# Group-normalised attention layers with residual updates over a batch of maps

A Trainium2 kernel in raw Bass, and a series of changes to it. Each change is traced through the code, then its result is given.

The kernel runs 18 attention windows in pairs (an opening pair, then one pair per batch of eight), followed by a third phase of eight pixel tiles per batch. In the windows TensorE forms scores and products in PSUM, ScalarE takes exponentials, GpSimd adds part of the softmax sums and computes group-norm factors, and VectorE evacuates the `RING` banks, normalises and adds residuals. SP loads the next batch into `XIN` and stores and reloads `XRES`. Middle batches run in `Fori` loops; `Tally` objects carry the semaphore counts and bank indices across the turns. Order between engines comes from counted semaphores such as `xn_ready`, `xin_in`, `ring_full`/`ring_free`, `pool_gn` and `half_done`.

## The inputs

The reference program's inputs, by name, type and shape:

~~~text
x: float32 [8, 256, 32, 32]
L0_conv_concepts: float32 [128, 32]
L0_conv_w_theta: float32 [32, 256]
L0_conv_w_phi: float32 [32, 256]
L0_conv_w_g: float32 [32, 256]
L0_conv_w_o: float32 [256, 32]
L0_conv_gamma_sa: float32 []
L0_conv_gamma_moca: float32 []
L1_conv_conv_w: float32 [10, 256]
L1_conv_conv_b: float32 [10]
L1_conv_lin1_w: float32 [40, 10]
L1_conv_lin2_w: float32 [10, 40]
L1_conv_gamma: float32 [1]
L2_conv_gn_scale: float32 [256]
L2_conv_gn_bias: float32 [256]
L2_conv_w_qkv: float32 [768, 256]
L2_conv_b_qkv: float32 [768]
L2_conv_w_proj: float32 [256, 256]
L2_conv_b_proj: float32 [256]
L3_conv_norm_w: float32 [256]
L3_conv_norm_b: float32 [256]
L3_conv_qkv_w: float32 [768, 256]
L3_conv_qkv_b: float32 [768]
L3_conv_proj_w: float32 [256, 256]
L3_conv_proj_b: float32 [256]
~~~

## The kernel

This version passes the check below. Parts that the changes do not touch are left out, as marked.

~~~python
from contextlib import ExitStack
import concourse.bass as bass
from concourse import mybir
B, C, N, P = 8, 256, 1024, 128
CT = C // P
HALF = 512
MT = N // P
D = 32
H = P // D
K = 10
STEPS = 2 * MT
EXPS = H * STEPS
BANKS = 3
POOL_TILES = (0, 1, 2, 4, 5)
POOL_SUMS = len(POOL_TILES) - 1
FIRST_SUMMED = 3
INVERT_AT = 2
SPREAD_AT = 5
NHEAD = C // D
EPS = 1e-5
QK_COLS = CT * 2 * 2 * P
V_COLS = CT * C
P_COLS = CT * C
W3_COLS = CT * 3 * C
class Tally:
    def __init__(self, banks=BANKS):
        self.base, self.k, self.banks = 0, 0, banks
    def add(self, n=1):
        self.k += n
        return self.base + self.k
    def now(self):
        return self.base + self.k
    def slot(self):
        return (self.k - 1) % self.banks
    def restart(self, banks):
        self.base, self.k, self.banks = self.base + self.k, 0, banks
    def enter(self, turn, per):
        self.start, self.per = self.base + self.k, per
        self.base, self.k = self.start + turn * per, 0
    def leave(self, turns):
        assert self.k == self.per
        self.base, self.k = self.start + turns * self.per, 0
def wait(eng, sem, value):
    if isinstance(value, int) and value <= 0:
        return
    eng.wait_ge(sem, value)
def wait_apart(eng, sem, value, passed):
    if isinstance(value, int) and value <= 0:
        return
    eng.wait_ge(sem, value)
    if not isinstance(value, int):
        eng.sem_inc(passed, 1)
DVE_COST = {"v": 7, "post": 6, "stats": 25, "gn": 6, "qk": 15, "max": 6, "spread": 6}
def window_jobs(post=False, prep=False, nxt=True, gn=False, trail=True):
    jobs = [[] for _ in range(STEPS)]
    if trail:
        jobs[SPREAD_AT].append(("spread", -1))
    jobs[MT + SPREAD_AT].append(("spread", 0))
    if nxt:
        jobs[0].append(("v", 0))
        jobs[1].append(("v", 1))
    if gn:
        jobs[1].append(("stats",))
        jobs[3].append(("gn", 0))
        jobs[5].append(("gn", 1))
    if post:
        for n in range(4):
            jobs[6 + n // 2].append(("post", n // 2, n % 2))
    if prep:
        for n in range(4):
            jobs[9 + 2 * (n // 2) + n % 2].append(("qk", n // 2, n % 2))
    if nxt:
        tiles = [("max", h, t, half) for h in range(H) for t in range(MT) for half in range(2)]
        load = [sum(DVE_COST[j[0]] for j in step) for step in jobs]
        steps = range(2, STEPS - 1)
        room = min(r for r in range(200)
                   if sum(max(0, r - load[s]) // DVE_COST["max"] for s in steps) >= len(tiles))
        for s in steps:
            n = max(0, room - load[s]) // DVE_COST["max"]
            jobs[s] += tiles[:n]
            tiles = tiles[n:]
        assert not tiles
    return jobs
AFTER = [("reread", 0)]
# ... lines 85 to 89 left out
def after_jobs():
    jobs = [[] for _ in range(STEPS)]
    jobs[2].append(("spread", -1))
    jobs[MT + SPREAD_AT].append(("spread", 0))
    for n, stage in enumerate(AFTER):
        jobs[3 + n // 2].append(stage)
    return jobs
# ... lines 97 to 107 left out
def program(nc, x, w_l0, w_o, concepts, concepts_t, gammas, conv_w, conv_wt, conv_b, lin1_t, lin2_t,
            qk_pack, v_pack, p_pack, w3_pack, b3_row, p3_pack, consts, out):
    f32, f32r = mybir.dt.float32, mybir.dt.float32r
    ALU, ACT, AX = mybir.AluOpType, mybir.ActivationFunctionType, mybir.AxisListType
# ... lines 112 to 114 left out
    with ctx:
        def sb(name, shape, dt=f32):
            return ctx.enter_context(nc.sbuf_tensor(name, shape, dt))
        def sem(name):
            return ctx.enter_context(nc.semaphore(name))
        X = sb("X", [P, B, CT, N])
        QS = [sb(f"QS{i}", [3 * D + 2, H, N], f32r) for i in range(2)]
        KS = [sb(f"KS{i}", [3 * D + 2, H, N], f32r) for i in range(2)]
        HI = sb("HI", [P, 2, N], f32r)
        LO = sb("LO", [P, 2, N], f32r)
        VT = [sb(f"VT{i}", [P, MT, P]) for i in range(2)]
        PR = sb("PR", [P, 4, 2 * HALF])
        ACC = sb("ACC", [P, 2, 2 * HALF])
        OHU = [sb(f"OHU{i}", [P, 2, HALF]) for i in range(2)]
        OH = [[OHU[i][:, h, :] for h in range(2)] for i in range(2)]
        RC = sb("RC", [P, HALF])
        R16 = sb("R16", [P, HALF // D])
        MX = sb("MX", [P, H, MT, 2])
        NM = sb("NM", [P, H, MT])
        NMH = sb("NMH", [P, H, MT], f32r)
        NML = sb("NML", [P, H, MT], f32r)
        ONES = sb("ONES", [P, P])
        XIN, XRES, XN = X[:, 0], X[:, 1], X[:, 2]
        WREG = X[:, 3].rearrange("p t n -> p (t n)")
        WREG2 = X[:, 4].rearrange("p t n -> p (t n)")
        WREG3 = X[:, 6].rearrange("p t n -> p (t n)")
        WQK_ALL = WREG[:, 0:QK_COLS + 8]
        WQK = WQK_ALL[:, 0:QK_COLS].rearrange("p (t u w c) -> p t u w c", t=CT, u=2, w=2)
        BQK = WQK_ALL[:, QK_COLS:QK_COLS + 4].rearrange("p (u w) -> p u w", u=2)
        GNS = WQK_ALL[:, QK_COLS + 4:QK_COLS + 6]
        GNB = WQK_ALL[:, QK_COLS + 6:QK_COLS + 8]
        WV_ALL = WREG[:, 1152:1152 + V_COLS + C]
        WV = WV_ALL[:, 0:V_COLS].rearrange("p (t c) -> p t c", t=CT)
        BV = WV_ALL[:, V_COLS:V_COLS + C]
        WP_ALL = WREG2[:, 0:P_COLS + CT]
        WP = WP_ALL[:, 0:P_COLS].rearrange("p (t c) -> p t c", t=CT)
        BP = WP_ALL[:, P_COLS:P_COLS + CT]
# ... lines 152 to 158 left out
        TWO = slice(3 * D, 3 * D + 2)
# ... lines 160 to 162 left out
        DEEP = [PR[:, n, :] for n in range(4)] + [X[:, b, n, :] for b in (5, 7) for n in range(2)]
        def exps(i, s, pair):
            return DEEP[(2 * s + pair) % (4 if i is None else 8)]
        PQ = X[:, 5].rearrange("p t n -> p (t n)")
        PV = [PR[:, 2 * n:2 * n + 2, :].rearrange("p a q -> p (a q)") for n in range(2)]
        QC = [HI[:, 0, C * n:C * n + C].bitcast(f32) for n in range(2)]
        VC = [HI[:, 1, C * n:C * n + C].bitcast(f32) for n in range(4)]
# ... lines 170 to 173 left out
        OT = ACC[:, :, :]
        BN6 = sb("BN6", [P, CT, 2, 6])
        MV = sb("MV", [P, CT, 2])
        MG = sb("MG", [P, CT])
        DEV = sb("DEV", [P, CT])
        S2 = sb("S2", [P, CT])
        VE = sb("VE", [P, CT])
        RSTD = sb("RSTD", [P, CT])
        GA = sb("GA", [P, CT])
        GT = sb("GT", [P, CT])
        GB = sb("GB", [P, CT])
        MHALF = sb("MHALF", [P, CT])
        CST = sb("CST", [P, 4 * P + H])
        IDENT, GROUP, BLOCK, BMASK = (CST[:, 0:P], CST[:, P:2 * P], CST[:, 2 * P:3 * P], CST[:, 3 * P:3 * P + H])
        SPREAD = CST[:, 3 * P + H:4 * P + H]
        WL0 = sb("WL0", [P, CT, 3 * D])
        WO = sb("WO", [P, H, C])
        CON = sb("CON", [P, D])
        CONT = sb("CONT", [P, H, P])
        GAM = sb("GAM", [P, 3])
        CW = sb("CW", [P, C])
        CW3 = sb("CW3", [P, C])
        CWT = sb("CWT", [P, CT, D])
        CB = sb("CB", [P, 1])
        L1T = sb("L1T", [P, 4 * K])
        L2T = sb("L2T", [4 * K, D])
        ZB = sb("ZB", [P, P])
        RW = sb("RW", [P, 1])
        RWS = sb("RWS", [P, 1])
        WORK = [(HI.rearrange("p a n -> p (a n)").bitcast(f32), LO.rearrange("p a n -> p (a n)").bitcast(f32)),
                (PR[:, 0:2, :].rearrange("p a n -> p (a n)"), PR[:, 2:4, :].rearrange("p a n -> p (a n)"))]
        LATC = [OHU[g].rearrange("p h q -> p (h q)") for g in range(2)]
        LAT = [VT[g].rearrange("p t c -> p (t c)") for g in range(2)]
        ENC = sb("ENC", [P, HALF])
        E = [WORK[g][0].rearrange("p (j q) -> p j q", q=P) for g in range(2)]
        PT = [WORK[g][1].rearrange("p (j q) -> p j q", q=HALF) for g in range(2)]
        OM = [WORK[g][0][:, 0:N] for g in range(2)]
        SQ = [WORK[g][0][:, N:2 * N] for g in range(2)]
        NRM = [WORK[g][1][:, 0:N] for g in range(2)]
        NRI = [WORK[g][1][:, N:2 * N] for g in range(2)]
        PRB = LAT
        CW4 = [LATC[g].rearrange("p (j c) -> p j c", j=H) for g in range(2)]
        CM4 = sb("CM4", [P, 4, H])
        CS = sb("CS", [P, 4 * H])
        CR = sb("CR", [P, 4 * H])
        PSM = sb("PSM", [P, 2])
        POOLED = sb("POOLED", [P, 1])
        PM = sb("PM", [P, H])
        HID = sb("HID", [4 * K, H])
        ZE = sb("ZE", [P, 1])
        RG = sb("RG", [P, 1])
        ST = ctx.enter_context(nc.psum_tensor("ST", [P, BANKS, HALF], f32))
        RING = ctx.enter_context(nc.psum_tensor("RING", [P, BANKS, HALF], f32))
        AV = ctx.enter_context(nc.psum_tensor("AV", [P, HALF], f32))
        SUM = ctx.enter_context(nc.psum_tensor("SUM", [P, HALF], f32))
# ... lines 229 to 255 left out
        x_out = sem("x_out")
        xin_in = sem("xin_in")
        xres_in = sem("xres_in")
        wqk_in = sem("wqk_in")
# ... lines 260 to 262 left out
        var_ready = sem("var_ready")
        pool_gn = sem("pool_gn")
        xn_ready = sem("xn_ready")
        y_ready = sem("y_ready")
        passed = sem("passed")
        y_out = sem("y_out")
        w3_in = sem("w3_in")
        qkv3 = sem("qkv3")
        copied3 = sem("copied3")
# ... lines 272 to 276 left out
        o_ready3 = sem("o_ready3")
        tr_done3 = sem("tr_done3")
        ot_done3 = sem("ot_done3")
        block = ctx.enter_context(nc.Block())
        def iteration(i, window, tallies, turns=None):
            u = 2 * i + 2
            last = isinstance(i, int) and i == B - 1
            first = isinstance(i, int) and i == 0
            window(u, 0, window_jobs(post=not first, prep=not last, gn=not last), i)
            window(u + 1, 1, window_jobs(prep=not last, nxt=not last, gn=last), i)
        RING_PER = 2 + 2 + 4 + 2 + 4 + 64 + 2 + 2 + 4 + 64
        TURNS = B - 2
        def tile_slots(b, slot):
            for t in range(MT):
                slot(b, t)
        @block.sync
        def _(sp):
            def load(dst, src, s):
                sp.dma_start(dst, src).then_inc(s, 16)
            def stacks(u, par):
                wait_apart(sp, stage_ready, u + 1, passed)
                wait(sp, st_full, EXPS * (u - 1))
                for h in range(H):
                    rows = slice(D * h, D * h + D)
                    for j, (q, k) in enumerate(((HI, HI), (LO, HI), (HI, LO))):
                        load(QS[par][D * j:D * j + D, h, :].bitcast(f32), q[rows, 0, :].bitcast(f32), stk[h])
                        load(KS[par][D * j:D * j + D, h, :].bitcast(f32), k[rows, 1, :].bitcast(f32), stk[h])
            def rows(u, par):
                for h in range(H):
                    wait(sp, negmax_ready, H * u + h + 1)
                    for r, src in ((3 * D, NMH), (3 * D + 1, NML)):
                        load(QS[par][r:r + 1, h, :].rearrange("o (p t) -> o p t", t=MT).bitcast(f32),
                             src[:, h, :].bitcast(f32), rows_in[h])
# ... lines 310 to 314 left out
            load(CON[:, :], concepts, w_in)
            sp.wait_ge(zeroed, 1)
            load(CWT[:, :, 0:K], conv_wt.rearrange("(t p) o -> p t o", p=P), w_in)
            load(L2T[:, 0:K], lin2_t, w_in)
# ... lines 319 to 330 left out
            for g in range(2):
                sp.wait_ge(x_final, g + 1)
                for b in range(H * g, H * g + H):
                    load(out_d[b], X[:, b], x_out)
                if g == 0:
                    sp.wait_ge(x_out, 16 * H)
                    load(XIN, out_d[0], xin_in)
                    load(WQK_ALL, qk_pack, wqk_in)
                    load(WV_ALL, v_pack, wv_in)
                    stacks(2, 0)
            rows(2, 0)
            def sp_iteration(i):
                u = 2 * i + 2
                first, last = isinstance(i, int) and i == 0, isinstance(i, int) and i == B - 1
                wait_apart(sp, xn_ready, CT * (i + 1), passed)
                load(XIN, out_d[(i + 1) % B] if isinstance(i, int) else out_d[bass.ds(i + 1, 1)][0], xin_in)
                stacks(u + 1, 1)
                if first:
                    sp.wait_ge(x_out, 16 * B)
                    load(WP_ALL, p_pack, wp_in)
                    load(P3_ALL, p3_pack, w3_in)
                    load(W3_ALL, w3_pack, w3_in)
                if not first:
                    wait_apart(sp, y_ready, i, passed)
                    load(out_d[i - 1] if isinstance(i, int) else out_d[bass.ds(i - 1, 1)][0], XRES, y_out)
                rows(u + 1, 1)
                if not last:
                    stacks(u + 2, 0)
                wait_apart(sp, y_out, 16 * i, passed)
                load(XRES, out_d[i] if isinstance(i, int) else out_d[bass.ds(i, 1)][0], xres_in)
                if not last:
                    rows(u + 2, 0)
            sp_iteration(0)
            with sp.Fori(1, B - 1) as i:
                sp_iteration(i)
            sp_iteration(B - 1)
            sp.wait_ge(half_done, 2 * (2 * B + 2))
            load(B3, b3_row.broadcast_to([2, 3 * C]), w3_in)
            sp.wait_ge(y_ready, B)
            load(out_d[B - 1], XRES, y_out)
            sp.wait_ge(y_out, 16 * B)
            load(XRES, out_d[0], xres_in)
            def sp_batch(b):
                wait_apart(sp, xn_ready, CT * (B + b + 1), passed)
                load(XIN, out_d[b + 1] if isinstance(b, int) else out_d[bass.ds(b + 1, 1)][0], xin_in)
            def sp_store(b):
                wait_apart(sp, y_ready, B + b + 1, passed)
                load(out_d[b] if isinstance(b, int) else out_d[bass.ds(b, 1)][0], XRES, y_out)
                wait_apart(sp, y_out, 16 * (B + b + 1), passed)
                load(XRES, out_d[b + 1] if isinstance(b, int) else out_d[bass.ds(b + 1, 1)][0], xres_in)
            sp_batch(0)
            with sp.Fori(1, B - 1) as b:
                sp_batch(b)
                sp_store(b - 1)
            sp_store(B - 2)
            sp.wait_ge(y_ready, 2 * B)
            load(out_d[B - 1], XRES, y_out)
            sp.wait_ge(y_out, 16 * 2 * B)
        @block.tensor
        def _(pe):
# ... lines 391 to 393 left out
            def bank():
                wait(pe, ring_free, ring.add() - ring.banks)
                return RING[:, ring.slot(), :]
            def all_read():
                wait(pe, ring_free, ring.now())
            def qk_l0(g, which, half):
# ... lines 400 to 416 left out
            def max_scores(u, par, h, t, half):
                if t == 0 and half == 0:
                    wait(pe, stk[h], 96 * (u + 1))
                mm(bank(), QS[par][0:3 * D, h, t:N:MT], KS[par][0:3 * D, h, HALF * half:HALF * half + HALF],
                   start=True, stop=True).then_inc(ring_full, 1)
# ... lines 422 to 445 left out
            def sums(u, s, i):
# ... lines 447 to 453 left out
                if mt == MT - 1:
                    wait(pe, pool_used, 2 * POOL_SUMS * (2 * u + half + 1))
                    for h in range(H):
                        last = mm(SUM[D * h:D * h + D, :], ONES[:, 0:D],
                                  ACC[:, h // 2, HALF * (h % 2):HALF * (h % 2) + HALF], start=False, stop=True)
                    last.then_inc(half_done, 1)
            def v_product(u, part, batch, unit):
                dst = bank()
                if part == 0:
# ... lines 463 to 468 left out
                last.then_inc(ring_full, 1)
            def qk_product(which, half, batch, unit):
                dst = bank()
                if which == 0 and half == 0:
                    pe.wait_ge(wqk_in, 16)
                    wait(pe, xn_ready, CT * (batch + 1))
                for t in range(CT):
                    last = mm(dst, WQK[:, t, unit, which, :], XN[:, t, HALF * half:HALF * half + HALF],
                              start=(t == 0), stop=(t == CT - 1))
                last.then_inc(ring_full, 1)
            def group_sums(k, batch):
                dst = bank()
                wait(pe, gn_ready, 2 * batch + k + 1)
                mm(dst[:, 0:CT], GROUP, MV[:, :, 0] if k == 0 else S2[:, :],
                   start=True, stop=True).then_inc(ring_full, 1)
            def output_product(o, half, batch):
                dst = bank()
                if o == 0 and half == 0:
                    pe.wait_ge(wp_in, 16)
                    wait(pe, norm_done, 2 * (2 * batch + 4))
                for t in range(CT):
                    last = mm(dst, WP[:, t, P * o:P * o + P], OH[t][half],
                              start=(t == 0), stop=(t == CT - 1))
                last.then_inc(ring_full, 1)
            def spread(n):
                wait(pe, inverse_in, 16 * (n + 1))
                mm(bank(), SPREAD, RC[:, :], start=True, stop=True).then_inc(ring_full, 1)
            def window(u, par, jobs, i, trail=True):
                def run(todo):
                    for job in todo:
                        if job[0] == "spread":
                            spread(2 * u + job[1])
                        elif job[0] == "max":
                            max_scores(u + 1, 1 - par, *job[1:])
                        elif job[0] == "v" and i is None:
                            v_l0(1, job[1])
                        elif job[0] == "v":
                            v_product(u + 1, job[1], i + par, 1 - par)
                        elif job[0] == "qk":
                            qk_product(*job[1:], i + 1, par)
                        elif job[0] == "gn":
                            group_sums(job[1], i + 1)
                        elif job[0] == "post":
                            output_product(*job[1:], i - 1)
                        else:
                            after(0, job)
                for s in range(STEPS):
                    scores(u, par, s, (0,))
                    run(jobs[s][0:1])
                    scores(u, par, s, (1, 2))
                    run(jobs[s][1:2])
                    if s:
                        values(u, par, s - 1, i)
                    elif trail:
                        values(u - 1, 1 - par, STEPS - 1, i)
                    run(jobs[s][2:3])
                    scores(u, par, s, (3,))
                    run(jobs[s][3:4])
                    if s:
                        sums(u, s - 1, i)
                    elif trail:
                        sums(u - 1, STEPS - 1, i)
                    run(jobs[s][4:])
# ... lines 532 to 655 left out
            def transpose3(n):
                wait(pe, o_ready3, n + 1)
                wait(pe, ot_done3, n - 1)
                at = n if isinstance(n, int) else tile_at[0]
                dst, src = (AV, SUM)[at % 2], O3[at % 2]
                for t in range(CT):
                    last = nc.tensor.transpose(dst[:, P * t:P * t + P], src[:, P * t:P * t + P], IDENT)
                last.then_inc(tr_done3, 1)
            tile_at = [0]
            def slot(b, t):
                n = MT * b + t
                first = isinstance(b, int) and b == 0
                if t == 0:
                    wait(pe, xn_ready, CT * (B + b + 1))
                wait(pe, copied3, 2 * (n - 1))
                wait(pe, k_used3, n - 1)
                for c0, c1, dst in ((0, 2 * C, ST[:, t % 2, :]), (2 * C, 3 * C, V3[t % 2])):
                    for ct in range(CT):
                        mm(dst, XN[:, ct, P * t:P * t + P], W3[:, ct, c0:c1], start=(ct == 0), stop=False)
                    last = mm(dst, KS[0][TWO, 0, 0:P], B3S[:, c0:c1], start=False, stop=True)
                last.then_inc(qkv3, 1)
                if not (first and t < 4) and t % 4 == 3:
                    wait(pe, ot_done3, n - 3)
                    project3((t // 4 + 1) % 2)
                if not (first and t < 3):
                    tile_at[0] = (t - 3) % MT
                    transpose3(n - 3)
                if t in (5, 6) and not (isinstance(b, int) and b == B - 1):
                    group_sums(t - 5, B + b + 1)
            all_read()
            ring.restart(2)
            pe.wait_ge(w3_in, 16 * 3)
            pe.wait_ge(pe_ready, pe_need.add())
            tile_slots(0, slot)
            with pe.Fori(1, B - 1) as b:
                ring.enter(b - 1, 6)
                tile_slots(b, slot)
                ring.leave(TURNS)
            tile_slots(B - 1, slot)
            for n in range(MT * B - 3, MT * B):
                transpose3(n)
            pe.wait_ge(ot_done3, MT * B)
            project3(1)
        @block.scalar
        def _(act):
            cs = Tally()
            def keep_half(u, par, half):
                wait(act, half_done, 2 * u + half + 1)
                wait(act, norm_done, 2 * u + half)
                nc.scalar.activation(RC[:, :], SUM[:, :], ACT.Copy).then_inc(half_kept, 1)
                nc.scalar.activation(OH[par][half], AV[:, :], ACT.Copy).then_inc(half_kept, 1)
                wait(act, half_kept, 2 * (2 * u + half) + 1)
                act.dma_start(R16[:, :],
                              RC[0:P:D, :].rearrange("h (p c) -> h p c", p=D)).then_inc(sums_in, 16)
            def return_inverse(n):
                wait(act, inverted, n + 1)
                act.dma_start(RC[0:P:D, :].rearrange("h (p c) -> h p c", p=D),
                              R16[:, :]).then_inc(inverse_in, 16)
            def window(u, par, jobs, i, trail=True):
                for s in range(STEPS):
                    for h in range(H):
                        pair, one = h // 2, h % 2
                        wait(act, st_full, EXPS * u + H * s + h + 1)
                        if one == 0:
                            prior = s - (2 if i is None else 4)
                            wait(act, av_done, STEPS * u + prior + 1)
                            if prior % MT in POOL_TILES:
                                wait(act, pool_used, 2 * POOL_SUMS * (2 * u + prior // MT)
                                     + 2 * max(POOL_TILES.index(prior % MT) - 1, 0) + pair + 1)
                        nc.scalar.activation(exps(i, s, pair)[:, HALF * one:HALF * one + HALF],
                                             ST[:, (H * s + h) % BANKS, :], ACT.Exp,
                                             scale=1.0 if i is None else float(D) ** -0.5
                                             ).then_inc(exp_done, 1)
                    if s == 0 and trail:
                        keep_half(u - 1, 1 - par, 1)
                    if s == MT:
                        keep_half(u, par, 0)
                    if s == (1 if par == 1 and i is None else INVERT_AT) and trail:
                        return_inverse(2 * u - 1)
                    if s == MT + INVERT_AT:
                        return_inverse(2 * u)
                    if par == 1 and i is None:
                        for stage in jobs[s]:
                            after(0, stage)
            def after(g, stage):
                if stage[0] == "concepts":
                    act.wait_ge(cs_ready, cs.add())
                    nc.scalar.activation(E[g], E[g], ACT.Exp).then_inc(act_done, 1)
                elif stage[0] == "norms":
                    act.wait_ge(cs_ready, cs.add())
                    nc.scalar.activation(NRM[g], NRM[g], ACT.Sqrt).then_inc(act_done, 1)
                elif stage[0] == "gates":
                    act.wait_ge(cs_ready, cs.add())
                    nc.scalar.activation(ZE[:, :], ZE[:, :], ACT.Sigmoid).then_inc(act_done, 1)
            def apply3(batch):
                wait(act, pool_gn, 4 * (batch + 1))
                for t in range(CT):
                    nc.scalar.activation(XN[:, t], XIN[:, t], ACT.Identity, bias=GB[:, t:t + 1],
                                         scale=GA[:, t:t + 1]).then_inc(xn_ready, 1)
            act.wait_ge(cs_ready, cs.add())
            nc.scalar.activation(RWS[:, :], RW[:, :], ACT.Sqrt).then_inc(act_done, 1)
            window(0, 0, None, None, trail=False)
            window(1, 1, after_jobs(), None)
            keep_half(1, 1, 1)
            return_inverse(3)
            for stage in AFTER:
                after(1, stage)
            window(2, 0, None, 0, trail=False)
            window(3, 1, None, 0)
            with act.Fori(1, B - 1) as i:
                iteration(i, window, None)
            iteration(B - 1, window, None)
            apply3(B)
            keep_half(2 * B + 1, 1, 1)
            return_inverse(2 * (2 * B + 1) + 1)
            def exp3(n, at):
                wait(act, s_ready3, n + 1)
                nc.scalar.activation(S3[at % 2][:, :, :], S3[at % 2][:, :, :], ACT.Exp,
                                     scale=float(D) ** -0.5).then_inc(e_done3, 1)
            def keep3(n, at):
                wait(act, tr_done3, n + 1)
                nc.scalar.activation(OT[:, :, P * at:P * at + P],
                                     (AV, SUM)[at % 2][:, 0:C].rearrange("p (t q) -> p t q", t=CT),
                                     ACT.Copy).then_inc(ot_done3, 1)
            def slot(b, t):
                n = MT * b + t
                first = isinstance(b, int) and b == 0
                wait(act, qkv3, n + 1)
                wait(act, k_used3, n - 1)
                nc.scalar.activation(QC[t % 2], ST[:, t % 2, 0:C], ACT.Copy).then_inc(copied3, 1)
                wait(act, pv_done3, n - 3)
                nc.scalar.activation(VC[t % 4], V3[t % 2], ACT.Copy).then_inc(copied3, 1)
                if t == MT - 1 and not (isinstance(b, int) and b == B - 1):
                    apply3(B + b + 1)
                if not (first and t < 1):
                    exp3(n - 1, (t - 1) % MT)
                if not (first and t < 3):
                    keep3(n - 3, (t - 3) % MT)
            tile_slots(0, slot)
            with act.Fori(1, B - 1) as b:
                tile_slots(b, slot)
            tile_slots(B - 1, slot)
            exp3(MT * B - 1, MT - 1)
            for n in range(MT * B - 3, MT * B):
                keep3(n, n % MT)
        @block.gpsimd
        def _(pool):
            gn = Tally()
            def norm_factors(batch, scale, bias):
                wait(pool, var_ready, batch + 1)
                def link(ins):
                    ins.then_inc(pool_gn, 1)
                    wait_apart(pool, pool_gn, gn.add(), passed)
                link(nc.gpsimd.tensor_tensor(RSTD[:, :], VE[:, :], MHALF[:, :], ALU.pow))
                link(nc.gpsimd.tensor_tensor(GA[:, :], RSTD[:, :], scale, ALU.mult))
                link(nc.gpsimd.tensor_tensor(GT[:, :], MG[:, :], GA[:, :], ALU.mult))
                link(nc.gpsimd.tensor_tensor(GB[:, :], bias, GT[:, :], ALU.subtract))
            def norm_apply(batch):
                pool.wait_ge(wqk_in, 16)
                norm_factors(batch, GNS, GNB)
                for t in range(CT):
                    nc.gpsimd.tensor_scalar(XN[:, t], XIN[:, t], GA[:, t:t + 1], GB[:, t:t + 1],
                                            ALU.mult, ALU.add).then_inc(xn_ready, 1)
            def window(u, par, jobs, i):
                for s in range(STEPS):
                    half, mt = s // MT, s % MT
                    if mt in POOL_TILES[1:]:
                        rank = POOL_TILES.index(mt)
                        for pair in range(2):
                            wait_apart(pool, exp_done, EXPS * u + H * s + 2 * pair + 2, passed)
                            if rank == 1:
                                wait_apart(pool, half_done, 2 * u + half, passed)
                                so_far = exps(i, s - 1, pair)
                            else:
                                wait_apart(pool, pool_used, 2 * POOL_SUMS * (2 * u + half) + 2 * (rank - 2)
                                           + pair + 1, passed)
                                so_far = ACC[:, pair, :]
                            nc.gpsimd.tensor_tensor(ACC[:, pair, :], so_far, exps(i, s, pair),
                                                    ALU.add).then_inc(pool_used, 1)
                    if jobs and ("gn", 1) in jobs[s]:
                        if par == 0:
                            norm_apply(i + 1)
                        else:
                            pool.wait_ge(w3_in, 16 * 2)
                            norm_factors(B, GNS3, GNB3)
            nc.gpsimd.memset(MHALF[:, :], -0.5)
            window(0, 0, None, None)
            window(1, 1, None, None)
            norm_apply(0)
            window(2, 0, window_jobs(prep=True, gn=True), 0)
            window(3, 1, None, 0)
            with pool.Fori(1, B - 1) as i:
                gn.enter(i - 1, 4)
                iteration(i, window, None)
                gn.leave(TURNS)
            iteration(B - 1, window, None)
            def products(n, at):
                wait(pool, p_ready3, n + 1)
                wait(pool, copied3, 2 * n + 2)
                wait(pool, o_ready3, n - 1)
                nc.gpsimd.tensor_tensor(
                    PV[at % 2].rearrange("p (h d g) -> p h d g", h=NHEAD, d=D),
                    S3[at % 2][:, :, :].unsqueeze(2).broadcast_to([P, NHEAD, D, NHEAD]),
                    VC[at % 4].rearrange("p (g d) -> p d g", d=D).unsqueeze(1).broadcast_to(
                        [P, NHEAD, D, NHEAD]), ALU.mult).then_inc(pv_done3, 1)
            def slot(b, t):
                n = MT * b + t
                if not (isinstance(b, int) and b == 0 and t < 1):
                    products(n - 1, (t - 1) % MT)
                if t == 6 and not (isinstance(b, int) and b == B - 1):
                    norm_factors(B + b + 1, GNS3, GNB3)
            tile_slots(0, slot)
            with pool.Fori(1, B - 1) as b:
                gn.enter(b - 1, 4)
                tile_slots(b, slot)
                gn.leave(TURNS)
            tile_slots(B - 1, slot)
            products(MT * B - 1, MT - 1)
        @block.vector
        def _(dve):
            ring = Tally()
            steps = Tally()
            acts = Tally()
            def link(ins, alone=False):
                ins.then_inc(dve_step, 1)
                if alone:
                    wait_apart(dve, dve_step, steps.add(), passed)
                else:
                    dve.wait_ge(dve_step, steps.add())
            def bank():
                wait(dve, ring_full, ring.add())
                return RING[:, ring.slot(), :]
            def own():
                dve.wait_ge(ring_free, ring.now())
            def split_qk(bias, which, half, u, done):
                src = bank()
                cols = slice(HALF * half, HALF * half + HALF)
                if which == 0 and half == 0:
                    for h in range(H):
                        wait(dve, stk[h], 96 * u)
                link(nc.vector.tensor_scalar(HI[:, which, cols], src, bias, None, ALU.add))
                nc.vector.scalar_tensor_tensor(out=LO[:, which, cols], in0=src, scalar=bias,
                                               in1=HI[:, which, cols].bitcast(f32), op0=ALU.add,
                                               op1=ALU.subtract).then_inc(ring_free, 1)
                if done:
                    own()
                    dve.sem_inc(stage_ready, 1)
            def keep_v(u, par, part, bias):
                src = bank()
                wait(dve, half_done, 2 * (u - 1))
                nc.vector.tensor_tensor(VT[par][:, 4 * part:4 * part + 4, :],
                                        src.rearrange("p (m c) -> p m c", c=P),
# ... lines 908 to 922 left out
            def invert(n):
                wait(dve, half_kept, 2 * (n + 1))
                wait(dve, sums_in, 16 * (n + 1))
                nc.vector.reciprocal(R16[:, :], R16[:, :]).then_inc(inverted, 1)
            def normalise(par, half):
                nc.vector.tensor_tensor(OH[par][half], OH[par][half], bank(), ALU.mult).then_inc(ring_free, 1)
                own()
                dve.sem_inc(norm_done, 1)
            def statistics(batch):
                wait(dve, xin_in, 16 * (batch + 1))
                for t in range(CT):
                    for half in range(2):
                        last = nc.vector.bn_stats(BN6[:, t, half, :], XIN[:, t, HALF * half:HALF * half + HALF])
                link(last, alone=True)
                link(nc.vector.bn_aggr(MV[:, 0, :], BN6[:, 0]), alone=True)
                link(nc.vector.bn_aggr(MV[:, 1, :], BN6[:, 1]))
                dve.sem_inc(gn_ready, 1)
            def group_stats(k, batch):
                src = bank()
                if k == 0:
                    nc.vector.tensor_copy(MG[:, :], src[:, 0:CT]).then_inc(ring_free, 1)
                    own()
                    link(nc.vector.tensor_tensor(DEV[:, :], MV[:, :, 0], MG[:, :], ALU.subtract))
                    link(nc.vector.tensor_tensor(S2[:, :], DEV[:, :], DEV[:, :], ALU.mult))
                    link(nc.vector.tensor_tensor(S2[:, :], S2[:, :], MV[:, :, 1], ALU.add))
                    dve.sem_inc(gn_ready, 1)
                else:
                    nc.vector.tensor_scalar(VE[:, :], src[:, 0:CT], EPS, None, ALU.add).then_inc(ring_free, 1)
                    own()
                    dve.sem_inc(var_ready, 1)
            def residual(o, half, batch, bias):
                src = bank()
                cols = slice(HALF * half, HALF * half + HALF)
                if o == 0 and half == 0:
                    wait(dve, xres_in, 16 * (batch + 1))
                nc.vector.scalar_tensor_tensor(out=XRES[:, o, cols], in0=src, scalar=bias[:, o:o + 1],
                                               in1=XRES[:, o, cols], op0=ALU.add,
# ... lines 960 to 963 left out
            def window(u, par, jobs, i, trail=True):
                def run(todo):
                    for job in todo:
                        if job[0] == "spread":
                            normalise(1 - par if job[1] else par, 1 if job[1] else 0)
                        elif job[0] == "max":
                            row_max(u + 1, 1 - par, *job[1:])
                        elif job[0] == "v" and i is None:
                            keep_v(1, 1, job[1], ZB[:, :])
                        elif job[0] == "v":
                            keep_v(u + 1, 1 - par, job[1], BV[:, P * (1 - par):P * (1 - par) + P])
                        elif job[0] == "qk":
                            split_qk(BQK[:, par, job[1]:job[1] + 1], *job[1:], u + 2, job[1:] == (1, 1))
                        elif job[0] == "stats":
                            statistics(i + 1)
                        elif job[0] == "gn":
                            group_stats(job[1], i + 1)
                        elif job[0] == "post":
                            residual(*job[1:], i - 1, BP)
                        else:
                            after(0, job)
                for s in range(STEPS):
                    run(jobs[s][0:3])
                    if s == (1 if par == 1 and i is None else INVERT_AT) and trail:
                        invert(2 * u - 1)
                    if s == MT + INVERT_AT:
                        invert(2 * u)
                    run(jobs[s][3:])
            def reread(dst, src):
                link(nc.vector.transpose(dst.rearrange("p (a c) -> p a c", c=D),
                                         src.rearrange("p (l a) -> p a l", a=D)))
                dve.sem_inc(pe_ready, 1)
# ... lines 996 to 1154 left out
            def step(ins):
                ins.then_inc(dve_step, 1)
                return steps.add()
            def scores3(n, t, prior):
                grid = [P, NHEAD, NHEAD, D]
                if n is not None:
                    S = S3[t % 2][:, :, :]
# ... lines 1162 to 1196 left out
            def slot(b, t):
                n = MT * b + t
                first, last = isinstance(b, int) and b == 0, isinstance(b, int) and b == B - 1
                scores3(n, t, None if first and t < 1 else n - 1)
                if not (first and t < 2):
                    outputs3(n - 2, (t - 2) % MT)
                if t == 3 and not first:
                    for o in range(CT):
                        residual(o, 1, B + b - 1, BP3)
                if t == 7:
                    for o in range(CT):
                        residual(o, 0, B + b, BP3)
                if t == 4 and not last:
                    statistics(B + b + 1)
                if t in (5, 6) and not last:
                    group_stats(t - 5, B + b + 1)
            dve.wait_ge(w3_in, 16 * 3)
            link(nc.vector.tensor_scalar(B3N, B3, -1.0, None, ALU.mult))
            link(nc.vector.scalar_tensor_tensor(out=B3S, in0=B3N.bitcast(f32),
                                                scalar=IDENT[TWO, 3 * D + 1:3 * D + 2],
                                                in1=B3, op0=ALU.mult, op1=ALU.add))
            dve.sem_inc(pe_ready, 1)
            tile_slots(0, slot)
            with dve.Fori(1, B - 1) as b:
                ring.enter(b - 1, 6)
                steps.enter(b - 1, 16 + 16 + 6)
                tile_slots(b, slot)
                ring.leave(TURNS)
                steps.leave(TURNS)
            tile_slots(B - 1, slot)
            scores3(None, MT, MT * B - 1)
            for n in range(MT * B - 2, MT * B):
# ... lines 1229 to 1231 left out
def kernel(**inputs):
# ... lines 1233 to 1236 left out
    def column(v):
        return v.reshape(CT, P).T
    def rows(w):
        return w.T.reshape(CT, P, C).transpose(1, 0, 2)
    def packs(wq, wk, wv, wp, bq, bk, bv, bp, scale, bias):
        qk = np.stack([rows(wq).reshape(P, CT, 2, P), rows(wk).reshape(P, CT, 2, P)], axis=3)
        bqk = np.stack([column(bq), column(bk)], axis=2)
        return (np.concatenate([qk.reshape(P, -1), bqk.reshape(P, -1), column(scale), column(bias)], axis=1),
                np.concatenate([rows(wv).reshape(P, -1), np.broadcast_to(bv[None], (P, C))], axis=1),
                np.concatenate([rows(wp).reshape(P, -1), column(bp)], axis=1))
# ... lines 1247 to 1280 left out
    for name, v in arrays.items():
        v = np.ascontiguousarray(v)
        fed[f"in_{name}"] = v
        args.append(nc.dram_tensor(f"in_{name}", v.shape, mybir.dt.from_np(v.dtype), kind="ExternalInput").ap())
    args.append(nc.dram_tensor("out_y", (B, C, N), mybir.dt.float32, kind="ExternalOutput").ap())
# ... lines 1286 to 1289 left out
~~~

## The check

Each version is built for the chip and then run in the instruction-level simulator with its race detector on. The run must end, and the outputs must be finite and agree with the reference within bounds. A version can fail by a data race (a PSUM bank conflict among them), a semaphore race, a deadlock, NaN or inf, wrong values, a read of memory that it has not written, or a refusal by the build. The simulator fills memory that was never written with NaN and refuses most reads of bytes that still belong to an earlier tile.

## Change 1, to the kernel above

~~~diff
--- before.py
+++ after.py
@@ -283,7 +283,7 @@
             last = isinstance(i, int) and i == B - 1
             first = isinstance(i, int) and i == 0
             window(u, 0, window_jobs(post=not first, prep=not last, gn=not last), i)
-            window(u + 1, 1, window_jobs(prep=not last, nxt=not last, gn=last), i)
+            window(u + 1, 1, window_jobs(prep=not last, nxt=not last), i)
         RING_PER = 2 + 2 + 4 + 2 + 4 + 64 + 2 + 2 + 4 + 64
         TURNS = B - 2
         def tile_slots(b, slot):
@@ -342,8 +342,9 @@
             def sp_iteration(i):
                 u = 2 * i + 2
                 first, last = isinstance(i, int) and i == 0, isinstance(i, int) and i == B - 1
-                wait_apart(sp, xn_ready, CT * (i + 1), passed)
-                load(XIN, out_d[(i + 1) % B] if isinstance(i, int) else out_d[bass.ds(i + 1, 1)][0], xin_in)
+                if not last:
+                    wait_apart(sp, xn_ready, CT * (i + 1), passed)
+                    load(XIN, out_d[i + 1] if isinstance(i, int) else out_d[bass.ds(i + 1, 1)][0], xin_in)
                 stacks(u + 1, 1)
                 if first:
                     sp.wait_ge(x_out, 16 * B)
@@ -689,8 +690,10 @@
             tile_slots(0, slot)
             with pe.Fori(1, B - 1) as b:
                 ring.enter(b - 1, 6)
+                all_read()
                 tile_slots(b, slot)
                 ring.leave(TURNS)
+            all_read()
             tile_slots(B - 1, slot)
             for n in range(MT * B - 3, MT * B):
                 transpose3(n)
@@ -747,11 +750,6 @@
                 elif stage[0] == "gates":
                     act.wait_ge(cs_ready, cs.add())
                     nc.scalar.activation(ZE[:, :], ZE[:, :], ACT.Sigmoid).then_inc(act_done, 1)
-            def apply3(batch):
-                wait(act, pool_gn, 4 * (batch + 1))
-                for t in range(CT):
-                    nc.scalar.activation(XN[:, t], XIN[:, t], ACT.Identity, bias=GB[:, t:t + 1],
-                                         scale=GA[:, t:t + 1]).then_inc(xn_ready, 1)
             act.wait_ge(cs_ready, cs.add())
             nc.scalar.activation(RWS[:, :], RW[:, :], ACT.Sqrt).then_inc(act_done, 1)
             window(0, 0, None, None, trail=False)
@@ -765,9 +763,13 @@
             with act.Fori(1, B - 1) as i:
                 iteration(i, window, None)
             iteration(B - 1, window, None)
-            apply3(B)
             keep_half(2 * B + 1, 1, 1)
             return_inverse(2 * (2 * B + 1) + 1)
+            def apply3(batch):
+                wait(act, pool_gn, 4 * (batch + 1))
+                for t in range(CT):
+                    nc.scalar.activation(XN[:, t], XIN[:, t], ACT.Identity, bias=GB[:, t:t + 1],
+                                         scale=GA[:, t:t + 1]).then_inc(xn_ready, 1)
             def exp3(n, at):
                 wait(act, s_ready3, n + 1)
                 nc.scalar.activation(S3[at % 2][:, :, :], S3[at % 2][:, :, :], ACT.Exp,
@@ -785,12 +787,13 @@
                 nc.scalar.activation(QC[t % 2], ST[:, t % 2, 0:C], ACT.Copy).then_inc(copied3, 1)
                 wait(act, pv_done3, n - 3)
                 nc.scalar.activation(VC[t % 4], V3[t % 2], ACT.Copy).then_inc(copied3, 1)
-                if t == MT - 1 and not (isinstance(b, int) and b == B - 1):
-                    apply3(B + b + 1)
                 if not (first and t < 1):
                     exp3(n - 1, (t - 1) % MT)
                 if not (first and t < 3):
                     keep3(n - 3, (t - 3) % MT)
+                if t == MT - 1 and not (isinstance(b, int) and b == B - 1):
+                    apply3(B + b + 1)
+            apply3(B)
             tile_slots(0, slot)
             with act.Fori(1, B - 1) as b:
                 tile_slots(b, slot)
@@ -833,11 +836,7 @@
                             nc.gpsimd.tensor_tensor(ACC[:, pair, :], so_far, exps(i, s, pair),
                                                     ALU.add).then_inc(pool_used, 1)
                     if jobs and ("gn", 1) in jobs[s]:
-                        if par == 0:
-                            norm_apply(i + 1)
-                        else:
-                            pool.wait_ge(w3_in, 16 * 2)
-                            norm_factors(B, GNS3, GNB3)
+                        norm_apply(i + 1)
             nc.gpsimd.memset(MHALF[:, :], -0.5)
             window(0, 0, None, None)
             window(1, 1, None, None)
@@ -864,6 +863,8 @@
                     products(n - 1, (t - 1) % MT)
                 if t == 6 and not (isinstance(b, int) and b == B - 1):
                     norm_factors(B + b + 1, GNS3, GNB3)
+            pool.wait_ge(w3_in, 16 * 3)
+            norm_factors(B, GNS3, GNB3)
             tile_slots(0, slot)
             with pool.Fori(1, B - 1) as b:
                 gn.enter(b - 1, 4)
@@ -1216,6 +1217,9 @@
                                                 scalar=IDENT[TWO, 3 * D + 1:3 * D + 2],
                                                 in1=B3, op0=ALU.mult, op1=ALU.add))
             dve.sem_inc(pe_ready, 1)
+            statistics(B)
+            for k in range(2):
+                group_stats(k, B)
             tile_slots(0, slot)
             with dve.Fori(1, B - 1) as b:
                 ring.enter(b - 1, 6)
~~~

The change takes batch `B`'s group norm out of the last window, placing its VectorE, GpSimd and ScalarE parts before `tile_slots(0, slot)`, skips the last iteration's `XIN` load, and adds `all_read()` calls. Two things are to be checked: whether `xin_in` reaches the count `statistics(B)` awaits with `out_d[0]` in `XIN`, and whether TensorE fills a `RING` bank for each `group_stats(k, B)`.

Each load into `XIN` adds 16 to `xin_in`. One stands before `sp_iteration(0)`, and `sp_iteration` now loads only under `if not last`, for `i` = 0 to 6. That makes eight loads, 128, and `XIN` holds `out_d[7]`. `statistics(B)` waits for `16 * (batch + 1)` = 144. SP's next load into `XIN` is in `sp_batch(0)`, behind `xn_ready` at 18. GpSimd's eight `norm_apply` calls give 16; the other two belong to `apply3(B)`, which waits for `pool_gn` at 36. The last four of those come from `norm_factors(B, GNS3, GNB3)`, which waits for `var_ready` at 9. Only `group_stats(1, B)` raises that, and VectorE has it after `statistics(B)`. VectorE waits for SP, SP for ScalarE, ScalarE for GpSimd, and GpSimd for VectorE.

The last window's job list has no `gn`, and `slot` issues `group_sums` only for `B + b + 1`. After `ring.restart(2)` TensorE has only the `w3_in` and `pe_ready` waits before `slot(0, 0)` and its wait for 18, so no bank is filled for `group_stats(0, B)`. That is a second fault; VectorE stops earlier, in `statistics(B)`.

Verdict: it deadlocks.

Result: the version deadlocked.

~~~text
DeadlockException: Deadlock detected!
simulate(): machine quiescent with 59 timeline(s) still parked — deadlock:
  core 0 I-11380: parked on SemWait { wait: SyncWait { sync_type: semaphore, id: 134, ant_name: Some("xin_in"), wait_mode: sem_ge_imm, wait_value: Some(144), wait_reg: None }, receive_overhead_ns: 7 }
  core 0 I-11381: parked on DeviceAcquire { device: Engine { engine: DVE, component: WAIT_STAGE }, role: OTHER, parts: DeviceParts { mask: 65535, mode: 0 } }
  core 0 I-11382: parked on DeviceAcquire { device: Engine { engine: DVE, component: WAIT_STAGE }, role: OTHER, parts: DeviceParts { mask: 65535, mode: 0 } }
  core 0 I-11383: parked on DeviceAcquire { device: Engine { engine: DVE, component: WAIT_STAGE }, role: OTHER, parts: DeviceParts { mask: 65535, mode: 0 } }
[cut]
~~~

## Change 2, to the kernel above

~~~diff
--- before.py
+++ after.py
@@ -283,7 +283,7 @@
             last = isinstance(i, int) and i == B - 1
             first = isinstance(i, int) and i == 0
             window(u, 0, window_jobs(post=not first, prep=not last, gn=not last), i)
-            window(u + 1, 1, window_jobs(prep=not last, nxt=not last, gn=last), i)
+            window(u + 1, 1, window_jobs(prep=not last, nxt=not last), i)
         RING_PER = 2 + 2 + 4 + 2 + 4 + 64 + 2 + 2 + 4 + 64
         TURNS = B - 2
         def tile_slots(b, slot):
@@ -342,8 +342,9 @@
             def sp_iteration(i):
                 u = 2 * i + 2
                 first, last = isinstance(i, int) and i == 0, isinstance(i, int) and i == B - 1
-                wait_apart(sp, xn_ready, CT * (i + 1), passed)
-                load(XIN, out_d[(i + 1) % B] if isinstance(i, int) else out_d[bass.ds(i + 1, 1)][0], xin_in)
+                if not last:
+                    wait_apart(sp, xn_ready, CT * (i + 1), passed)
+                    load(XIN, out_d[i + 1] if isinstance(i, int) else out_d[bass.ds(i + 1, 1)][0], xin_in)
                 stacks(u + 1, 1)
                 if first:
                     sp.wait_ge(x_out, 16 * B)
@@ -364,9 +365,10 @@
             with sp.Fori(1, B - 1) as i:
                 sp_iteration(i)
             sp_iteration(B - 1)
-            sp.wait_ge(half_done, 2 * (2 * B + 2))
+            sp.wait_ge(xn_ready, CT * B)
+            load(XIN, out_d[0], xin_in)
+            sp.wait_ge(y_ready, B)
             load(B3, b3_row.broadcast_to([2, 3 * C]), w3_in)
-            sp.wait_ge(y_ready, B)
             load(out_d[B - 1], XRES, y_out)
             sp.wait_ge(y_out, 16 * B)
             load(XRES, out_d[0], xres_in)
@@ -686,11 +688,15 @@
             ring.restart(2)
             pe.wait_ge(w3_in, 16 * 3)
             pe.wait_ge(pe_ready, pe_need.add())
+            for k in range(2):
+                group_sums(k, B)
             tile_slots(0, slot)
             with pe.Fori(1, B - 1) as b:
                 ring.enter(b - 1, 6)
+                all_read()
                 tile_slots(b, slot)
                 ring.leave(TURNS)
+            all_read()
             tile_slots(B - 1, slot)
             for n in range(MT * B - 3, MT * B):
                 transpose3(n)
@@ -747,11 +753,6 @@
                 elif stage[0] == "gates":
                     act.wait_ge(cs_ready, cs.add())
                     nc.scalar.activation(ZE[:, :], ZE[:, :], ACT.Sigmoid).then_inc(act_done, 1)
-            def apply3(batch):
-                wait(act, pool_gn, 4 * (batch + 1))
-                for t in range(CT):
-                    nc.scalar.activation(XN[:, t], XIN[:, t], ACT.Identity, bias=GB[:, t:t + 1],
-                                         scale=GA[:, t:t + 1]).then_inc(xn_ready, 1)
             act.wait_ge(cs_ready, cs.add())
             nc.scalar.activation(RWS[:, :], RW[:, :], ACT.Sqrt).then_inc(act_done, 1)
             window(0, 0, None, None, trail=False)
@@ -765,9 +766,13 @@
             with act.Fori(1, B - 1) as i:
                 iteration(i, window, None)
             iteration(B - 1, window, None)
-            apply3(B)
             keep_half(2 * B + 1, 1, 1)
             return_inverse(2 * (2 * B + 1) + 1)
+            def apply3(batch):
+                wait(act, pool_gn, 4 * (batch + 1))
+                for t in range(CT):
+                    nc.scalar.activation(XN[:, t], XIN[:, t], ACT.Identity, bias=GB[:, t:t + 1],
+                                         scale=GA[:, t:t + 1]).then_inc(xn_ready, 1)
             def exp3(n, at):
                 wait(act, s_ready3, n + 1)
                 nc.scalar.activation(S3[at % 2][:, :, :], S3[at % 2][:, :, :], ACT.Exp,
@@ -785,12 +790,13 @@
                 nc.scalar.activation(QC[t % 2], ST[:, t % 2, 0:C], ACT.Copy).then_inc(copied3, 1)
                 wait(act, pv_done3, n - 3)
                 nc.scalar.activation(VC[t % 4], V3[t % 2], ACT.Copy).then_inc(copied3, 1)
-                if t == MT - 1 and not (isinstance(b, int) and b == B - 1):
-                    apply3(B + b + 1)
                 if not (first and t < 1):
                     exp3(n - 1, (t - 1) % MT)
                 if not (first and t < 3):
                     keep3(n - 3, (t - 3) % MT)
+                if t == MT - 1 and not (isinstance(b, int) and b == B - 1):
+                    apply3(B + b + 1)
+            apply3(B)
             tile_slots(0, slot)
             with act.Fori(1, B - 1) as b:
                 tile_slots(b, slot)
@@ -833,11 +839,7 @@
                             nc.gpsimd.tensor_tensor(ACC[:, pair, :], so_far, exps(i, s, pair),
                                                     ALU.add).then_inc(pool_used, 1)
                     if jobs and ("gn", 1) in jobs[s]:
-                        if par == 0:
-                            norm_apply(i + 1)
-                        else:
-                            pool.wait_ge(w3_in, 16 * 2)
-                            norm_factors(B, GNS3, GNB3)
+                        norm_apply(i + 1)
             nc.gpsimd.memset(MHALF[:, :], -0.5)
             window(0, 0, None, None)
             window(1, 1, None, None)
@@ -864,6 +866,8 @@
                     products(n - 1, (t - 1) % MT)
                 if t == 6 and not (isinstance(b, int) and b == B - 1):
                     norm_factors(B + b + 1, GNS3, GNB3)
+            pool.wait_ge(w3_in, 16 * 3)
+            norm_factors(B, GNS3, GNB3)
             tile_slots(0, slot)
             with pool.Fori(1, B - 1) as b:
                 gn.enter(b - 1, 4)
@@ -1216,6 +1220,9 @@
                                                 scalar=IDENT[TWO, 3 * D + 1:3 * D + 2],
                                                 in1=B3, op0=ALU.mult, op1=ALU.add))
             dve.sem_inc(pe_ready, 1)
+            statistics(B)
+            for k in range(2):
+                group_stats(k, B)
             tile_slots(0, slot)
             with dve.Fori(1, B - 1) as b:
                 ring.enter(b - 1, 6)
~~~

The change moves batch `B`'s group norm, with its `XIN` load, from the last window to just before `tile_slots(0, slot)`, gates the `B3` load by `y_ready`, and adds `all_read()` calls. Two things are to be checked: whether no earlier access to `B3`'s bytes is pending once `y_ready` reaches `B`, and whether `group_sums(k, B)` and `group_stats(k, B)` pair on the same `RING` banks.

In the kernel the `B3` load stands behind `half_done` at 36, both halves of 18 windows. The new gate, `y_ready` at 8, is the count on which SP stores batch 7's `XRES`. Batch 7's `output_product` waits for `norm_done` at 2 * (2 * 7 + 4) = 36. The 36th `normalise` needs `spread(35)`, hence `return_inverse(35)`, `invert(35)` and `keep_half(17, 1, 1)`, which waits for `half_done` at 36. The new gate therefore contains the old one. The code after the `w3_in` waits for 48 on TensorE and VectorE holds none of batch 7's `output_product` or `residual` calls, so the later `B3` load cannot hold up its own gate.

SP's new load follows `xn_ready` at 16, when `norm_apply(7)` has read `XIN`, and is the ninth: `xin_in` reaches the 144 of `statistics(B)`. TensorE and VectorE each lose the same two `gn` jobs from window 17. After `ring.restart(2)` `group_sums(0, B)` takes bank 0 and `group_sums(1, B)` bank 1. VectorE's first `bank()` after `dve.sem_inc(pe_ready, 1)` meets TensorE's first after the restart, as the kernel's batch `B + 1` pair did, and `gn_ready` at 17 and 18 orders the operands. `var_ready` 9, `pool_gn` 36 and `xn_ready` 18 follow. Each later `all_read()` counts only banks already filled; the last of them are read by the `residual` calls at `t` 7, which need no TensorE work issued after that wait.

Verdict: it passes the check.

Result: the version passed the check.

## Change 3, on top of change 2

~~~diff
--- before.py
+++ after.py
@@ -693,10 +693,8 @@
             tile_slots(0, slot)
             with pe.Fori(1, B - 1) as b:
                 ring.enter(b - 1, 6)
-                all_read()
                 tile_slots(b, slot)
                 ring.leave(TURNS)
-            all_read()
             tile_slots(B - 1, slot)
             for n in range(MT * B - 3, MT * B):
                 transpose3(n)
~~~

The change removes the two `all_read()` calls that TensorE makes before `tile_slots(b, slot)` in the loop and before `tile_slots(B - 1, slot)`. Two things are to be checked: whether the `ring_free` wait in `bank()` alone covers VectorE's last read of each reused `RING` bank, and whether `ring.slot()` keeps alternating the two banks across `ring.enter` and `ring.leave`.

`bank()` waits for `ring_free` at `ring.add() - ring.banks`. After `ring.restart(2)` `banks` is 2, so hand-out n waits until n − 2 reads are counted. VectorE calls its own `bank()` in hand-out order, and the PSUM page of the Trainium skill states that its queue is a strict FIFO. A count of n − 2 therefore includes the read of hand-out n − 2, the previous contents of the same bank. Only hand-out n − 1 can still be unread, and it lies in the other bank. The removed calls waited for that read too, which no matmul into the reused bank needs.

Let S be the count at the restart. Batch 0 hands out two banks before its slots, two at `t` 5 and 6 and two in `project3` at `t` 7, six in all. `ring.enter(b - 1, 6)` sets `base` to S + 6 + 6(b − 1) and `k` to 0. The first hand-out then takes bank 0 and waits for `base` − 1, that bank's last read; the second takes bank 1 and waits for `base`. `leave` asserts `self.k == self.per`, an even six, so every turn ends on bank 1 and batch 7 starts on bank 0.

Verdict: it passes the check.

Result: the version passed the check.
